# A change to a kernel

A Trainium2 kernel in raw Bass. Each change is traced through the code before it is run; then its result is given, and at the end why.

## The inputs

From the reference program:

~~~python
kernel_name = 'mk_gnn_preln_d1_gnn_r8_884bc8'
~~~

The reference program's inputs, by name, type and shape:

~~~text
x: float32 [12500, 128]
src: int32 [400000]
dst: int32 [400000]
edge_attr_32: float32 [400000, 32]
edge_weight1: float32 [400000, 1]
node_vec1: float32 [12500, 1]
L0_gnn_w_src: float32 [128, 128]
L0_gnn_b_src: float32 [128]
L0_gnn_w_dst: float32 [128, 128]
L0_gnn_fc_w1: float32 [32, 64]
L0_gnn_fc_b1: float32 [64]
L0_gnn_fc_w2: float32 [64, 64]
L0_gnn_fc_b2: float32 [64]
L0_gnn_fc_w3: float32 [64, 128]
L0_gnn_fc_b3: float32 [128]
L0_gnn_w_sep: float32 [128, 256]
L0_gnn_b_sep: float32 [256]
L0_gnn_alpha_dot: float32 [1, 8, 16]
L0_gnn_w_proj: float32 [128, 128]
L0_gnn_b_proj: float32 [128]
~~~

## The kernel

This version passes the check below. Parts that the changes do not touch are left out, as marked.

~~~python
import concourse.bass as bass
from concourse import mybir
from contextlib import ExitStack
P = 128
N, E, C = 12500, 400000, 128
RAD, FC = 32, 64
H, AH = 8, 16
NB = -(-N // P)
CE = 2 * P
REL_W = CE // 2
ROW_W = REL_W + CE
TE = 2 * CE
SUB = TE // P
NT = -(-E // CE)
G = 16
LAG = 30
NI = -(-(NT + NB - 1) // (2 * G)) * 2 * G
NTILE = NI // 2
NG = NTILE // G
TPAD = NI - NB + 1
EPAD = TPAD * CE
NK = NI // P
# ... lines 23 to 26 left out
AW = H * HV
# ... lines 28 to 34 left out
def need(eng, sem, count):
    if isinstance(count, int) and count <= 0:
        return
    eng.wait_ge(sem, count)
def drive(eng, body, total, unroll):
    last = total // unroll - 1
    for j in range(unroll):
        body(0, j)
    with eng.Fori(1, last) as g:
        for j in range(unroll):
            body(g, j)
    for i in range(last * unroll, total):
        body(i // unroll, i % unroll)
def stream(eng, step, last=NG + 2):
    for g in range(last):
        for j in range(G):
            step(g, j)
def gnn_kernel(nc, x, src, dst, edge_attr, edge_weight, w_src, b_src, w_dst, fc_w1, fc_b1, fc_w2, fc_b2,
# ... lines 53 to 57 left out
    def sb(name, shape, dt=f32):
        return ctx.enter_context(nc.sbuf_tensor(name, shape, dt))
# ... lines 60 to 69 left out
    src_s = dram("src_s", (TPAD, CE), i32)
    dst_s = dram("dst_s", (TPAD, CE))
    ea_s = dram("ea_s", (TPAD, CE))
# ... lines 73 to 78 left out
    mask_rows = dram("mask_rows", (NI, CE), bf16)
    pen_rows = dram("pen_rows", (NI + 1, CE), bf16)
# ... lines 81 to 83 left out
    with ctx:
# ... lines 85 to 93 left out
        w1 = sb("w1", [P, 2, P])
# ... lines 95 to 110 left out
        z_ps = ctx.enter_context(nc.psum_tensor("z_ps", [P, 2, 512], f32))
        xT_ps = ctx.enter_context(nc.psum_tensor("xT_ps", [P, 512], f32))
        a_ps = ctx.enter_context(nc.psum_tensor("a_ps", [P, 512], f32))
        v_ps = ctx.enter_context(nc.psum_tensor("v_ps", [P, 512], f32))
        sc_ps = ctx.enter_context(nc.psum_tensor("sc_ps", [P, 512], f32))
        rad_ps = ctx.enter_context(nc.psum_tensor("rad_ps", [P, 2, 512], f32))
        PS = [z_ps[:, 0]] + [v[:, :] for v in (xT_ps, a_ps, v_ps, sc_ps)] + [z_ps[:, 1], rad_ps[:, 0], rad_ps[:, 1]]
# ... lines 118 to 127 left out
        firsts = node_stage.enter_context(nc.sbuf_tensor("firsts", [1, NT - 1], f32))
        s_est = node_stage.enter_context(nc.semaphore("edges_stored"))
        tail = N - (NB - 1) * P
        with ExitStack() as part, nc.Block() as block:
            def tb(name, shape, dt=f32):
                return part.enter_context(nc.sbuf_tensor(name, shape, dt))
            def ts(name):
                return part.enter_context(nc.semaphore(name))
# ... lines 136 to 146 left out
            def _(sp):
                sp.dma_start(dst_in[:, :], dst.rearrange("(p j) -> p j", p=P)).then_inc(s_ein, 16)
                sp.dma_start(firsts_in[:, :], bass.AP(tensor=dst.tensor, offset=dst.offset + CE, ap=[[0, 1], [CE, NT - 1]]),
# ... lines 150 to 205 left out
        with ExitStack() as part, nc.Block() as block:
            def tb(name, shape, dt=f32):
                return part.enter_context(nc.sbuf_tensor(name, shape, dt))
            def ts(name):
                return part.enter_context(nc.semaphore(name))
# ... lines 211 to 229 left out
            for n in range(2):
                for moving in (False, True):
                    tag = f"{n}{int(moving)}"
                    n_digit = 4 if n == 0 else 2
                    loops.append((n, moving, n_digit, n_digit + (5 if moving else 1),
                                  ts("free" + tag), ts("loaded" + tag), ts("vector" + tag), ts("product" + tag),
# ... lines 236 to 368 left out
        with ExitStack() as part, nc.Block() as block:
            def tb(name, shape, dt=f32):
                return part.enter_context(nc.sbuf_tensor(name, shape, dt))
            def ts(name):
                return part.enter_context(nc.semaphore(name))
            S = 7
# ... lines 375 to 405 left out
            src_g = tb("src_g", [P, 2, CE], i32)
            ea_g = tb("ea_g", [P, 2, CE])
            drow = tb("drow", [P, 2, CE + 1])
            chg = tb("chg", [P, 2, CE])
            rel = tb("rel", [P, 2, CE])
            inside = tb("inside", [P, 2, CE])
            src_f = tb("src_f", [P, 2, CE])
            pen = tb("pen", [P, 2, CE], bf16)
            mask = tb("mask", [P, 2, CE], bf16)
            rel_b = tb("rel_b", [P, 2, CE], bf16)
            idx_t = tb("idx_t", [P, 2, CE], i32)
# ... lines 417 to 444 left out
            def _(sp):
                sp.wait_ge(s_wz, 1)
                loads = []
                for i in range(2):
                    cols = slice(FC * i, FC * (i + 1))
                    for r in range(2):
                        loads.append((w1[RAD * (2 * i + r):RAD * (2 * i + r + 1), r, cols], fc_w1))
# ... lines 452 to 500 left out
            def _(pool):
# ... lines 502 to 505 left out
                def gather_rows(k):
# ... lines 507 to 510 left out
                    need(pool, s_row, RS * (k - 1))
                    need(pool, s_out[u], 80 * (k // 2))
                    pool.sem_inc(s_go, 1)
                    at = bass.IndirectOffsetOnAxis(ap=chunk_c[:, k:k + 1], axis=0)
                    pool.indirect_dma_start(drow[:, u, 1:CE + 1], None, dst_s, at).then_inc(s_dg[u], 16)
# ... lines 516 to 522 left out
            def _(dve):
                for t in (w1, w2, adot):
# ... lines 525 to 535 left out
                for n, (a, z) in enumerate(pieces):
                    last = dve.tensor_scalar(below[:, a:z], PS[4 + n][:, 0:z - a], first_node[:, :], None, ALU.is_lt)
                last.then_inc(s_v, 1)
# ... lines 539 to 560 left out
                dve.tensor_scalar(prev_f[:, :], chunk_f[:, :], float(CE), -1.0, ALU.mult, ALU.add).then_inc(s_ci, 1)
# ... lines 562 to 596 left out
                def steering(n):
# ... lines 598 to 600 left out
                    elif n == 1:
                        dve.wait_ge(s_word, 4)
                        dve.tensor_tensor(moves[:, :, :], moves[:, :, :], weights[:, :, :], ALU.mult).then_inc(s_word, 1)
                    elif n == 2:
                        dve.wait_ge(s_word, 5)
                        dve.tensor_reduce(words[:, :], moves[:, :, :], mybir.AxisListType.X, ALU.add).then_inc(s_word, 1)
                    elif n == 3:
                        dve.wait_ge(s_word, 6)
                        dve.tensor_copy(steer[:, :], words[:, :])
                    elif n == 4:
# ... lines 611 to 613 left out
                        for q in range(4):
                            last = dve.tensor_scalar(adot[:, q, H * q:H * (q + 1)], adot_in[:, :], 0.8, None, ALU.mult)
                        last.then_inc(s_sel, 1)
                def src_rows(b):
                    dve.wait_ge(s_mm, b + 1)
                    need(dve, s_nst[b % S], 32 * (b // S))
# ... lines 620 to 623 left out
                def item_steps(k):
                    u = k % 2
                    b = RS * k
                    d = drow[:, u, 1:CE + 1]
                    need(dve, s_out[u], 80 * (k // 2))
                    need(dve, s_turn, k - 1)
# ... lines 630 to 633 left out
                    dve.tensor_tensor(chg[:, u], d, drow[:, u, 0:CE], ALU.not_equal).then_inc(s_row, 1)
# ... lines 635 to 644 left out
                    dve.tensor_reduce(item_rows[:, 1, k:k + 1], chg[:, u, 1:CE], mybir.AxisListType.X, ALU.add).then_inc(s_row, 1)
# ... lines 646 to 652 left out
                def indices(k):
                    u = k % 2
                    dve.wait_ge(s_turn, k + 1)
                    need(dve, s_out[u], 80 * (k // 2))
                    dve.tensor_copy(idx_t[:, u].rearrange("p (i r) -> p i r", r=2),
                                    turned_ps[u][:, 0:CE].rearrange("p (r i) -> p i r", r=2)).then_inc(s_idxd, 1)
                    dve.tensor_copy(rel_tab[:, CE * k:CE * (k + 1)].rearrange("p (i r) -> p i r", r=2),
                                    turned_ps[u][:, CE:2 * CE].rearrange("p (r i) -> p i r", r=2)).then_inc(s_idxd, 1)
# ... lines 661 to 676 left out
                first, inner = (lines[:, n, 0:NI].rearrange("o (t i) -> o t i", i=2) for n in range(2))
# ... lines 678 to 681 left out
                dve.tensor_tensor(rows_b, by_group(inner[:, :, 0]), by_group(first[:, :, 1]), ALU.add).then_inc(s_pens, 1)
# ... lines 683 to 685 left out
                dve.tensor_tensor(rows_f, rows_b, by_group(first[:, :, 0]), ALU.add).then_inc(s_pens, 1)
# ... lines 687 to 689 left out
            def _(act):
# ... lines 691 to 695 left out
                def norm(b):
                    need(act, s_hT, b - 1)
                    act.activation(h[:, b % 2, :], xs[:, b, :], ACT.Relu, bias=shift[:, b:b + 1], scale=rstd[:, b:b + 1]).then_inc(s_h, 1)
                def copy_hT(b):
                    act.wait_ge(s_hT, b + 1)
                    need(act, s_mm, b - 1)
                    act.activation(hT[:, b % 2, :], PS[b % 2][:, 0:C], ACT.Copy).then_inc(s_hTs, 1)
                def first_part(b):
                    act.wait_ge(s_mm, b + 1)
                    need(act, s_nst[b % S], 32 * (b // S))
# ... lines 706 to 721 left out
            def _(pe):
                pe.wait_ge(s_v, 1)
                for n, (a, z) in enumerate(pieces):
                    last = pe.matmul(PS[4 + n][:, 0:z - a], lhsT=ones[0:1, :], rhs=firsts[:, a:z], start=True, stop=True)
                last.then_inc(s_table, 1)
                pe.wait_ge(s_v, 5)
                for n in range(2):
                    for k in range(NK):
                        last = pe.matmul(PS[3][:, NK * n + k:NK * n + k + 1], lhsT=begun[0:NB, P * k + 1 - n:P * (k + 1) + 1 - n], rhs=ones_b[0:NB, 0:1],
                                         start=True, stop=True)
                last.then_inc(s_table, 1)
# ... lines 733 to 737 left out
                def transpose(b):
                    pe.wait_ge(s_h, b + 1)
                    need(pe, s_hTs, b - 1)
                    pe.transpose(PS[b % 2][:, 0:C], h[:, b % 2, :], ident[:, :]).then_inc(s_hT, 1)
                def product(b):
# ... lines 743 to 746 left out
                    need(pe, s_p1, b - 1)
                    pe.matmul(PS[4 + b % 2][:, 0:C], lhsT=hT[:, b % 2, :], rhs=wnode[:, C:2 * C], start=True, stop=True)
                    pe.matmul(PS[2 + b % 2][:, 0:C], lhsT=hT[:, b % 2, :], rhs=wnode[:, 0:C], start=True, stop=True).then_inc(s_mm, 1)
                def turn(k):
                    u = k % 2
                    need(pe, s_idxd, 2 * (k - 1))
# ... lines 753 to 755 left out
                    for r in range(2):
                        last = pe.transpose(turned_ps[u][:, CE + r * P:CE + (r + 1) * P], rel[:, u, r * P:(r + 1) * P], ident[:, :])
                    last.then_inc(s_turn, 1)
                transpose(0)
                transpose(1)
                for b in range(NB):
                    product(b)
# ... lines 763 to 779 left out
        with ExitStack() as part, nc.Block() as block:
            def tb(name, shape, dt=f32):
                return part.enter_context(nc.sbuf_tensor(name, shape, dt))
            def ts(name):
                return part.enter_context(nc.semaphore(name))
            U, R, V = 4, 4, 32
            KS = 21
            AHEAD = U - 1
            UA = 8
            AHEAD_A = UA - 1
            NPAIR = NTILE // 2
            X1, X2, XF = 2 * AW, 2 * AW + 32, 2 * AW + 64
            attr = tb("attr", [P, UA, P])
# ... lines 793 to 798 left out
            h2 = tb("h2", [P, 2 * CE])
            apart = tb("apart", [P, 4, CE])
# ... lines 801 to 826 left out
            s_attr = [ts(f"attr_in{u}") for u in range(UA // 2)]
# ... lines 828 to 832 left out
            s_z1, s_h1, s_z2, s_h2, s_rad, s_rads = ts("z1_done"), ts("h1_done"), ts("z2_done"), ts("h2_done"), ts("rad_done"), ts("rad_scaled")
            s_hotT, s_D, s_xT, s_msg = ts("hotT_done"), ts("dst_rows_done"), ts("xT_done"), ts("message_done")
            s_a, s_sil, s_al, s_v, s_vout = ts("alpha_in_done"), ts("silu_done"), ts("alpha_done"), ts("values_done"), ts("values_copied")
            s_sc, s_hot, s_wv, s_agg, s_run = ts("scores_done"), ts("hot_done"), ts("weighted"), ts("aggregated"), ts("run_done")
# ... lines 837 to 839 left out
            s_apart = ts("places_apart")
            def there(t):
                return not isinstance(t, int) or 0 <= t < NTILE
            def group(n):
                return not isinstance(n, int) or 0 <= n < NG
            def later(g, j, d):
                return g + (j + d) // G, (j + d) % G
# ... lines 847 to 852 left out
            def _(sp):
                at = {}
                to_come = {}
                def steer_to(g, j):
# ... lines 857 to 863 left out
                    for i in range(2):
# ... lines 865 to 867 left out
                        at["block"] = nc.s_assert_within(sp.snap(at["block"]), 0, NB - 1, skip_runtime_bounds_check_because="there are NB blocks")
# ... lines 869 to 872 left out
                def load_attr(g, j, attr_v):
                    t = G * g + j
                    u = t % UA
                    items = steer_to(g, j)
                    if t >= UA and t % 2 == 0:
                        need(sp, s_z1, (t - UA) // 2 + 1)
                    rows = slice(2 * RAD * (j % 2), 2 * RAD * (j % 2 + 1))
                    for i, (c, b) in enumerate(items):
                        sp.dma_start(attr[rows, 2 * (u // 2) + i], attr_v[bass.ds(c, 1)].rearrange("o f e -> (o f) e")).then_inc(s_attr[u // 2], 16)
                    to_come[t] = [b for c, b in items]
                def load(g, j):
# ... lines 884 to 886 left out
                    need(sp, s_D, t - U + 1)
# ... lines 888 to 890 left out
                    if t % 2 == 0:
                        need(sp, s_rads, k - 1)
                        sp.dma_start(rows_bc[:, k % 2].rearrange("p i w -> p (i w)"),
                                     edge_rows.rearrange("(k i) w -> k (i w)", i=4)[bass.ds(k, 1), :].broadcast_to((P, 4 * ROW_W))).then_inc(s_rows[k % 2], 16)
                def load_masks(n):
                    need(sp, s_soft, KS * n - 1)
# ... lines 897 to 905 left out
                def store(g, j):
                    k = (G * g + j) // 2
                    sp.wait_ge(s_run, 4 * k + 4)
                    sp.dma_start(sums[bass.ds(4 * k, 4)].rearrange("i p c -> p i c"),
                                 run[:, 2 * (k % 2):2 * (k % 2) + 2].rearrange("p n i c -> p (n i) c")).then_inc(s_rst[k % 2], 16)
                def stepper(attr_v):
                    def step(g, j):
                        t = G * g + j
                        if there(t + AHEAD_A):
                            load_attr(*later(g, j, AHEAD_A), attr_v)
                        if there(t + AHEAD):
                            load(*later(g, j, AHEAD))
                        if there(t) and j == 1:
                            if not (isinstance(g, int) and g == 0):
                                sp.wait_ge(s_gath[U - 1], 64 * U * g)
                                sp.dma_start(idx[:, 1], idx_rows[bass.ds(2 * g + 1, 1)].rearrange("o p c -> p (o c)")).then_inc(s_idx[1], 16)
                        if there(t) and j == 9 and group(g + 1):
                            sp.wait_ge(s_gath[U - 1], 64 * U * g + 128)
                            sp.dma_start(idx[:, 0], idx_rows[bass.ds(2 * g + 2, 1)].rearrange("o p c -> p (o c)")).then_inc(s_idx[0], 16)
                        if group(g) and j == 14:
                            load_masks(g)
                        if j % 2 == 0 and there(t - LAG - 1):
                            store(*later(g, j, -LAG - 1))
                    for half in range(2):
                        sp.dma_start(idx[:, half], idx_rows[half]).then_inc(s_idx[half], 16)
                    for j in range(AHEAD_A):
                        load_attr(0, j, attr_v)
                        if j < AHEAD:
                            load(0, j)
                    stream(sp, step)
                flag = sp.value_load(unsorted[0:1, 0:1], min_val=0, max_val=1)
                with sp.If(flag == 0):
                    stepper(attr_t)
                with sp.Else():
                    stepper(attr_t_sorted)
                for r in range(2):
                    sp.wait_ge(s_rst[r], 16 * (NPAIR // 2))
            @block.gpsimd
            def _(pool):
                def gather(g, j):
                    t = G * g + j
                    u = j % U
                    if j % 8 == 0:
                        pool.wait_ge(s_idx[j // 8], 16 * g + 16)
                    need(pool, s_xT, t - U + 1)
                    pool.sem_inc(s_go, 1)
                    for s in range(SUB):
                        at = SUB * (j % 8) + s
                        pool.indirect_dma_start(gath[:, u, s], None, msg_src,
                                                bass.IndirectOffsetOnAxis(ap=idx[:, j // 8, at:at + 1], axis=0)).then_inc(s_gath[u], 16)
                stream(pool, gather, NG)
            @block.vector
            def _(dve):
                def soft(n, j):
                    k = KS * n
                    if j == 1:
                        dve.wait_ge(s_sc, 4 * n + 4)
                        dve.wait_ge(s_pm, 160 * n + 160)
                        need(dve, s_wp, n)
                        dve.scalar_tensor_tensor(shifted[:, :], sc_ps[:, :], score_bias[:, :], mask[:, :], ALU.add, ALU.add).then_inc(s_soft, 1)
# ... lines 966 to 976 stand in the diff
                        dve.tensor_tensor(fwd[:, :], fwd[:, :], bwd[:, :], ALU.max).then_inc(s_soft, 1)
                    elif j == 6:
                        dve.wait_ge(s_x1, n + 1)
                        dve.tensor_copy(ends_h[:, :], rad_ps[0:H, 1, X1:X1 + 2 * G]).then_inc(s_soft, 1)
                        dve.wait_ge(s_soft, k + 7)
                        dve.tensor_tensor_scan(carry[:, 1:G + 1], row_pen[:, 0:G], ends_h[:, 0:G], carry[:, 0:1], ALU.add, ALU.max).then_inc(s_soft, 1)
                        dve.tensor_tensor_scan(carry[:, 18:18 + G][:, ::-1], row_pen[:, G:2 * G][:, ::-1], ends_h[:, G:2 * G][:, ::-1],
                                               -BIG, ALU.add, ALU.max).then_inc(s_soft, 1)
                        dve.wait_ge(s_soft, k + 9)
                        dve.tensor_tensor(drop[:, :], carry[:, 0:1], carry[:, 18:19], ALU.subtract).then_inc(s_soft, 1)
                    elif j == 8:
                        dve.wait_ge(s_soft, k + 10)
                        dve.tensor_scalar(drop[:, :], drop[:, :], 0.0, None, ALU.min).then_inc(s_soft, 1)
                        dve.wait_ge(s_x2, n + 1)
                        dve.tensor_tensor(carried[:, :, :], rad_ps[:, 1, X2:X2 + 2 * G].rearrange("p (w n) -> p w n", n=G),
                                          sel[:, :].unsqueeze(1).broadcast_to((P, 2, G)), ALU.mult).then_inc(s_soft, 1)
                        dve.wait_ge(s_soft, k + 12)
                        dve.tensor_reduce(carry_in[:, :], carried[:, :, :], mybir.AxisListType.X, ALU.add).then_inc(s_soft, 1)
                        dve.tensor_copy(carry[:, 0:1], carry[:, G:G + 1]).then_inc(s_soft, 1)
                    elif j == 9:
                        dve.wait_ge(s_soft, k + 14)
                        dve.tensor_tensor_scan(bwd[:, :], pen[:, 0:TE], fwd[:, :], carry_in[:, 0:1], ALU.add, ALU.max).then_inc(s_soft, 1)
                    elif j == 10:
                        dve.wait_ge(s_soft, k + 15)
                        dve.tensor_tensor_scan(fwd[:, :][:, ::-1], pen[:, 1:TE + 1][:, ::-1], bwd[:, :][:, ::-1], carry_in[:, 1:2],
                                               ALU.add, ALU.max).then_inc(s_soft, 1)
                        dve.wait_ge(s_soft, k + 16)
                        dve.tensor_tensor(shifted[:, :], shifted[:, :], fwd[:, :], ALU.subtract).then_inc(s_soft, 1)
                    elif j == 12:
                        dve.wait_ge(s_exp, n + 1)
                        dve.tensor_scalar(drop[:, :], drop[:, :], -1.0, None, ALU.add).then_inc(s_soft, 1)
                        dve.tensor_scalar(drop_hot[:, :], iota_row[0:H, :], rel_first[:, :], None, ALU.is_equal).then_inc(s_soft, 1)
                        dve.wait_ge(s_soft, k + 18)
                        dve.tensor_scalar(drop_w[:, :], ident[0:H, 0:H], drop[:, :], None, ALU.mult).then_inc(s_soft, 1)
                    elif j == 14:
                        dve.wait_ge(s_fp, n + 1)
                        dve.tensor_scalar(factor[:, :], rad_ps[:, 1, XF:XF + H], 1.0, None, ALU.add).then_inc(s_soft, 1)
                def scale_rad(g, j):
                    t = G * g + j
                    k = t // 2
                    dve.wait_ge(s_rad, k + 1)
                    dve.scalar_tensor_tensor(rads[:, j % 4:j % 4 + 2].rearrange("p n (i e) -> p (n i) e", i=2),
                                             rad_ps[:, :, :].rearrange("p n (i e) -> p (n i) e", i=2), b3[:, :],
                                             rows_bc[:, k % 2, :, REL_W:ROW_W], ALU.add, ALU.mult).then_inc(s_rads, 1)
                def mark(g, j):
                    a = G * g + j
                    u = j % 4
                    if a + LAG - 2 >= NTILE:
                        need(dve, s_agg, a - 2)
                    dve.tensor_tensor(hot[:, u:u + 2].rearrange("p n s q -> p (n s) q"), iota_row[:, :].unsqueeze(1).broadcast_to((P, 2 * SUB, P)),
                                      rel_tab[:, bass.ds(SUB * a, 2 * SUB)].unsqueeze(2).broadcast_to((P, 2 * SUB, P)), ALU.is_equal).then_inc(s_hot, 1)
                def weigh(g, j):
                    a = G * g + j
                    u = j % 4
                    if a + LAG - 1 >= NTILE:
                        need(dve, s_agg, a - 2)
                        if j == 0:
                            dve.wait_ge(s_wT, g + 1)
                    slot = G * (g % 2) + j
                    for n in range(2):
                        at = 32 * ((j + n) % 4) + H * (j // 4)
                        last = dve.tensor_tensor(wval[:, u + n], vals[:, slot + n],
                                                 wT[:, :, at:at + H].unsqueeze(3).broadcast_to((P, SUB, H, HV)), ALU.mult)
                    last.then_inc(s_wv, 1)
                def accumulate(g, j):
                    a = G * g + j
                    r = j % R
                    dve.wait_ge(s_agg, a + 1)
                    if j % 2:
                        need(dve, s_run, 2 * a)
                    before = run[:, (j - 1) % R, 1]
                    if j == 0:
                        dve.wait_ge(s_soft, KS * g + KS)
                        dve.tensor_tensor(rescaled[:, :].rearrange("p (h k) -> p h k", h=H), before.rearrange("p (h k) -> p h k", h=H),
                                          factor[:, :].unsqueeze(2).broadcast_to((P, H, HV)), ALU.mult).then_inc(s_clear, 1)
                        dve.wait_ge(s_clear, g + 2)
                        before = rescaled[:, :]
                    if j % 2 == 0:
                        need(dve, s_rst[r // 2], 16 * (4 * g + j // R))
                    dve.scalar_tensor_tensor(run[:, r, 0], before, keep[:, bass.ds(2 * a, 1)], rad_ps[:, j % 2, 0:AW],
                                             ALU.mult, ALU.add).then_inc(s_run, 1)
                    dve.wait_ge(s_run, 2 * a + 1)
                    dve.scalar_tensor_tensor(run[:, r, 1], run[:, r, 0], keep[:, bass.ds(2 * a + 1, 1)], rad_ps[:, j % 2, AW:2 * AW],
                                             ALU.mult, ALU.add).then_inc(s_run, 1)
                def step(g, j):
# ... lines 1062 to 1084 stand in the diff
                dve.wait_ge(s_clear, 1)
                scale_rad(0, 0)
                stream(dve, step)
            @block.scalar
            def _(act):
                def first(k):
                    act.wait_ge(s_z1, k + 1)
                    act.activation(h1[:, :, :, :].rearrange("p i r e -> p r i e"), z_ps[:, 0, :].rearrange("p (r i e) -> p r i e", r=2, i=2),
                                   ACT.Silu, bias=b1[:, :]).then_inc(s_h1, 1)
# ... lines 1094 to 1106 stand in the diff
                    act.wait_ge(s_v, t + 1)
                    act.activation(vals[:, G * (g % 2) + j, :, :, 0:AH], v_ps[:, :].rearrange("p (s h k) -> p s h k", s=SUB, h=H), ACT.Copy).then_inc(s_vout, 1)
                def step(g, j):
# ... lines 1110 to 1121 stand in the diff
                        act.activation(wT[:, :, :].rearrange("p s n -> p (s n)"), v_ps[:, :], ACT.Copy).then_inc(s_wT, 1)
# ... lines 1123 to 1154 stand in the diff
                    last.then_inc(s_rad, 1)
                def dst_part(g, j):
                    t = G * g + j
                    if j % 2 == 0:
                        pe.wait_ge(s_hotT, t // 2 + 1)
                    for i in range(2):
                        cols = slice(CE * i, CE * (i + 1))
                        for n in range(PARTS):
                            last = pe.matmul(xT_ps[:, cols], lhsT=win[:, j % U, i, n], rhs=hotT[:, j % 4, cols],
                                             start=(i == 0 and n == 0), stop=False, skip_group_check=True)
                    last.then_inc(s_D, 1)
                def aggregate(g, j):
                    a = G * g + j
                    if j % 2 == 0:
                        pe.wait_ge(s_wv, a // 2 + 1)
                    for i in range(2):
                        for r in range(2):
                            s = 2 * i + r
                            last = pe.matmul(rad_ps[:, j % 2, AW * i:AW * (i + 1)], lhsT=hot[:, j % 4, s], rhs=wval[:, j % 4, s].rearrange("p h k -> p (h k)"),
                                             start=(r == 0), stop=(r == 1))
                    last.then_inc(s_agg, 1)
                def scores(g, w):
                    pe.wait_ge(s_al, G * g + 4 * w + 4)
                    if w == 0:
                        need(pe, s_soft, KS * (g - 1) + 1)
                    for a in range(4):
                        last = pe.matmul(sc_ps[32 * a:32 * a + 32, :], lhsT=adot[:, w], rhs=sil[:, (4 * w + a) % 8], start=(w == 0), stop=(w == 3),
                                         tile_position=(0, 32 * a), skip_group_check=True)
                    last.then_inc(s_sc, 1)
                def soft(n, j):
                    if j == 6:
                        pe.wait_ge(s_soft, KS * n + 5)
                        pe.matmul(rad_ps[0:H, 1, X1:X1 + 2 * G], lhsT=head_of[:, :], rhs=ends[:, :], start=True, stop=True).then_inc(s_x1, 1)
                    elif j == 8:
                        pe.wait_ge(s_soft, KS * n + 9)
                        pe.matmul(rad_ps[:, 1, X2:X2 + G], lhsT=head_of_t[:, :], rhs=carry[:, 0:G], start=True, stop=True)
                        pe.matmul(rad_ps[:, 1, X2 + G:X2 + 2 * G], lhsT=head_of_t[:, :], rhs=carry[:, 19:19 + G], start=True, stop=True).then_inc(s_x2, 1)
                    elif j == 12:
                        pe.wait_ge(s_exp, n + 1)
                        need(pe, s_vout, min(G * (n + 1) + j, NTILE))
                        for s in range(SUB):
                            last = pe.transpose(v_ps[:, s * P:(s + 1) * P], shifted[:, s * P:(s + 1) * P], ident[:, :])
                        last.then_inc(s_wp, 1)
                    elif j == 14:
                        pe.wait_ge(s_soft, KS * n + 20)
                        pe.matmul(rad_ps[:, 1, XF:XF + H], lhsT=drop_hot[:, :], rhs=drop_w[:, :], start=True, stop=True).then_inc(s_fp, 1)
                def small_read(n, j):
                    if j in (7, 9, 15):
                        pe.wait_ge(s_soft, KS * n + {7: 7, 9: 12, 15: KS}[j])
                def step(g, j):
# ... lines 1205 to 1217 stand in the diff
                        aggregate(*later(g, j, -LAG))
                    if group(g - 1) and j in (6, 8, 14):
                        soft(g - 1, j)
                    if j % 4 == 0 and there(t - 1):
                        scores(g if j else g - 1, j // 4 - 1 if j else 3)
                    if group(g - 1) and j == 12:
                        soft(g - 1, j)
# ... lines 1225 to 1256 stand in the diff
            def tb(name, shape, dt=f32):
                return part.enter_context(nc.sbuf_tensor(name, shape, dt))
            def ts(name):
                return part.enter_context(nc.semaphore(name))
            S, NP, CH = 7, NB // 2, 14
            tail = N - (NB - 1) * P
            rows_x = tb("rows_x", [P, NB, C])
            agg = tb("agg", [P, S, 2, H, HV])
            den, share = tb("den", [P, S, 2, H]), tb("share", [P, S, 2])
            mean, meanT = tb("mean", [P, S, 2, C]), tb("meanT", [P, S, 2, C])
            bias_in, bias_t, bias_out, shared = tb("bias_in", [P, H, AH]), tb("bias_t", [P, P]), tb("bias_out", [P, C]), tb("shared", [P, 2, 2, C])
            s_in = [ts(f"sums_in{u}") for u in range(S)]
            s_x = [ts(f"rows_in{n}") for n in range(3)]
            s_inv, s_mean, s_xb = ts("reciprocal_steps"), ts("mean_steps"), ts("rows_biased")
            s_T, s_Ts, s_mm, s_fin = ts("meanT_done"), ts("meanT_copied"), ts("projected"), ts("out_ready")
            s_bias, s_bw, s_out = ts("biases_added"), ts("bias_projected"), ts("out_stored")
            def load_x(eng, c):
                if c < NB // CH - 1:
                    eng.dma_start(rows_x[:, CH * c:CH * (c + 1)], x[P * CH * c:P * CH * (c + 1), :].rearrange("(b p) c -> p b c", p=P)).then_inc(s_x[c % 3], 16)
                else:
                    eng.dma_start(rows_x[:, CH * c:NB - 1], x[P * CH * c:P * (NB - 1), :].rearrange("(b p) c -> p b c", p=P)).then_inc(s_x[c % 3], 16)
                    eng.dma_start(rows_x[0:tail, NB - 1], x[P * (NB - 1):N, :]).then_inc(s_x[c % 3], 16)
            def load_sums(eng, q, i):
                u = q % S
                last = eng.value_load(last_item[0:1, 2 * q + i:2 * q + i + 1], min_val=0, max_val=NI - 1)
                need(eng, s_mean, 2 * (q - S + 1))
                eng.dma_start(agg[:, u, i].rearrange("p h k -> p (h k)"), sums[bass.ds(last, 1)].rearrange("o p c -> p (o c)")).then_inc(s_in[u], 16)
            @block.sync
            def _(sp):
                def store(c):
                    sp.wait_ge(s_fin, CH // 2 * (c + 1))
                    if c < NB // CH - 1:
                        sp.dma_start(out[P * CH * c:P * CH * (c + 1), :].rearrange("(b p) c -> p b c", p=P), rows_x[:, CH * c:CH * (c + 1)]).then_inc(s_out, 16)
                    else:
                        sp.dma_start(out[P * CH * c:P * (NB - 1), :].rearrange("(b p) c -> p b c", p=P), rows_x[:, CH * c:NB - 1]).then_inc(s_out, 16)
                        sp.dma_start(out[P * (NB - 1):N, :], rows_x[0:tail, NB - 1]).then_inc(s_out, 16)
                for q in range(NP):
                    load_sums(sp, q, 0)
                    if q == 1:
                        load_x(sp, 0)
                    if q % S == S - 2 and q > S:
                        store(q // S - 1)
                store(NB // CH - 1)
                sp.wait_ge(s_out, 16 * (NB // CH + 1))
            @block.gpsimd
            def _(pool):
                pool.wait_ge(s_bw, 5)
                for q in range(NP):
                    pair = rows_x[:, 2 * q:2 * q + 2]
                    pool.wait_ge(s_mean, 2 * q + 2)
                    pool.tensor_tensor(shared[:, q % 2], bias_out[:, :].unsqueeze(1).broadcast_to((P, 2, C)),
                                       share[:, q % S].unsqueeze(2).broadcast_to((P, 2, C)), ALU.mult).then_inc(s_bias, 1)
                    pool.wait_ge(s_bias, 2 * q + 1)
                    pool.wait_ge(s_xb, q // (CH // 2) + 1)
                    pool.tensor_tensor(pair, pair, shared[:, q % 2], ALU.add).then_inc(s_bias, 1)
            @block.vector
            def _(dve):
                dve.memset(rows_x[:, NB - 1], 0.0).then_inc(s_bw, 1)
                dve.tensor_copy(bias_in[:, :, :], bval[:, :, 1, :]).then_inc(s_bw, 1)
# ... lines 1316 to 1327 left out
                def divide(q):
                    u = q % S
                    dve.wait_ge(s_inv, inverse_at(q))
                    need(dve, s_T, q - S + 1)
                    dve.tensor_tensor(mean[:, u].rearrange("p i (h k) -> p (i h) k", h=H), agg[:, u, :, :, 0:AH].rearrange("p i h k -> p (i h) k"),
                                      den[:, u].rearrange("p i h -> p (i h)").unsqueeze(2).broadcast_to((P, 2 * H, AH)), ALU.mult).then_inc(s_mean, 1)
                    need(dve, s_bias, 2 * (q - S) + 1)
# ... lines 1335 to 1359 left out
            def _(act):
# ... lines 1361 to 1364 left out
                for q in range(NP):
# ... lines 1366 to 1368 left out
                    if q % (CH // 2) == 0 and c < NB // CH:
                        need(act, s_xb, c - 2)
                        load_x(act, c)
                    act.wait_ge(s_T, q + 1)
                    need(act, s_mm, q - S + 1)
                    act.activation(meanT[:, q % S].rearrange("p i c -> p (i c)"), PS[q % 2][:, 0:2 * P], ACT.Copy).then_inc(s_Ts, 1)
            @block.tensor
            def _(pe):
# ... lines 1377 to 1380 left out
                def turn(q):
                    pe.wait_ge(s_mean, 2 * q + 1)
                    need(pe, s_Ts, q if q > 1 else 0)
                    for i in range(2):
                        last = pe.transpose(PS[q % 2][:, i * P:(i + 1) * P], mean[:, q % S, i], ident[:, :])
                    last.then_inc(s_T, 1)
                def project(q):
                    pe.wait_ge(s_Ts, q + 2)
                    need(pe, s_fin, q - 1)
                    for i in range(2):
                        last = pe.matmul(PS[2 + q % 2][:, i * C:(i + 1) * C], lhsT=meanT[:, q % S, i], rhs=wproj[:, :], start=True, stop=True)
                    last.then_inc(s_mm, 1)
# ... lines 1393 to 1422 left out
~~~

## The check

Each version is built for the chip and then run in the instruction-level simulator with its race detector on. The run must end, and the outputs must be finite and agree with the reference within bounds. A version can fail by a data race, a semaphore race, a deadlock, NaN or inf, wrong values, a read of memory that it has not written, or a refusal by the build. The simulator fills memory that was never written with NaN and refuses most reads of bytes that still belong to an earlier tile. The race detector takes semaphore waits and drains, with what follows from them, as order. Queue order serves between TensorE's matmuls and transposes, except in the row-tile case below; on another engine it does not order a compute instruction's write after an earlier compute instruction's read, whatever the distance. It also counts as data races, when nothing orders them, two engines on one PSUM bank and 32-partition quadrant, reads included; two matmuls from different row tiles of one tiling mode into one bank and quadrant; and two Pool instructions in which different Q7 cores both read or both write the same 16 partitions, the cores being counted from each operand's start partition. A wait on an engine's compute instruction covers its earlier compute instructions. Most reads of SBUF or PSUM bytes last written under another tensor's name are refused, padding included.

## Change 1, to the kernel above

~~~diff
--- before.py
+++ after.py
@@ -966,11 +966,11 @@
                     elif j == 2:
                         dve.wait_ge(s_soft, k + 1)
                         dve.tensor_tensor_scan(fwd[:, :], pen[:, 0:TE], shifted[:, :], -BIG, ALU.add, ALU.max).then_inc(s_soft, 1)
-                    elif j == 3:
+                    elif j == 4:
                         dve.tensor_tensor_scan(bwd[:, :][:, ::-1], pen[:, 1:TE + 1][:, ::-1], shifted[:, :][:, ::-1], -BIG, ALU.add, ALU.max).then_inc(s_soft, 1)
                         dve.wait_ge(s_soft, k + 2)
                         dve.tensor_scalar(ends[:, 0:G], sel[:, :], fwd[:, TE - 1:TE], None, ALU.mult).then_inc(s_soft, 1)
-                    elif j == 4:
+                    elif j == 5:
                         dve.wait_ge(s_soft, k + 4)
                         dve.tensor_scalar(ends[:, G:2 * G], sel[:, :], bwd[:, 0:1], None, ALU.mult).then_inc(s_soft, 1)
                         dve.wait_ge(s_soft, k + 5)
@@ -1062,23 +1062,30 @@
                     t = G * g + j
                     if there(t):
                         dve.wait_ge(s_xT, t + 1)
+                        if j % 2 == 0:
+                            dve.wait_ge(s_rads, t // 2 + 1)
                         dve.tensor_tensor(msgT[:, j % 2], xT_ps[:, :], rads[:, j % 4], ALU.mult).then_inc(s_msg, 1)
                     if group(g - 1) and j == 14:
                         soft(g - 1, j)
-                    if there(t - LAG):
-                        accumulate(*later(g, j, -LAG))
                     if j % 2 == 0:
                         if there(t + 2 - LAG):
                             mark(*later(g, j, 2 - LAG))
-                    elif there(t + 1 - LAG):
-                        weigh(*later(g, j, 1 - LAG))
-                    if group(g - 1) and j != 14:
-                        soft(g - 1, j)
+                        if there(t - LAG):
+                            accumulate(*later(g, j, -LAG))
+                        if group(g - 1) and j != 14:
+                            soft(g - 1, j)
+                    else:
+                        if there(t - LAG):
+                            accumulate(*later(g, j, -LAG))
+                        if there(t + 1 - LAG):
+                            weigh(*later(g, j, 1 - LAG))
+                        if there(t + 1):
+                            scale_rad(*later(g, j, 1))
                     if there(t):
                         dve.wait_ge(s_sil, t + 1)
                         dve.scalar_tensor_tensor(sil[:, j % 8], a_ps[:, :], 0.25, sil[:, j % 8], ALU.mult, ALU.add).then_inc(s_al, 1)
-                        if j % 2 and there(t + 1):
-                            scale_rad(*later(g, j, 1))
+                    if j % 2 and group(g - 1):
+                        soft(g - 1, j)
                 dve.memset(vals[:, :, :, :, AH], 1.0)
                 dve.memset(run[:, R - 1, 1], 0.0)
                 dve.memset(carry[:, :], -BIG).then_inc(s_clear, 1)
@@ -1094,13 +1101,12 @@
                 def second(k):
                     act.wait_ge(s_z2, k + 1)
                     act.activation(h2[:, :], z_ps[:, 1, :], ACT.Silu, bias=b2[:, :]).then_inc(s_h2, 1)
-                def prepare_hotT(g, j):
-                    t = G * g + j
-                    k = t // 2
+                def measure(g, j):
+                    k = (G * g + j) // 2
                     act.wait_ge(s_rows[k % 2], 80 * (k // 2) + 80)
                     act.activation(apart[:, :, :], rows_bc[:, k % 2, :, 0:REL_W].bitcast(bf16), ACT.Square, bias=row_below[:, :]).then_inc(s_apart, 1)
-                    act.wait_ge(s_apart, k + 2)
-                    need(act, s_D, t - 2)
+                def prepare_hotT(g, j):
+                    act.wait_ge(s_apart, (G * g + j) // 2 + 2)
                     act.activation(hotT[:, j % 4:j % 4 + 2].rearrange("p n (i e) -> p (n i) e", i=2), apart[:, :, :], ACT.Relu, bias=1.0, scale=-1.0).then_inc(s_hotT, 1)
                 def copy_values(g, j):
                     t = G * g + j
@@ -1110,12 +1116,9 @@
                     t = G * g + j
                     if there(t - 1):
                         copy_values(*later(g, j, -1))
-                    if there(t) and j % 2 == 0:
-                        k = t // 2
-                        if k + 1 < NPAIR:
-                            second(k + 1)
-                        if k + 2 < NPAIR:
-                            first(k + 2)
+                    if j % 2 and there(t + 1):
+                        second((t + 1) // 2)
+                        prepare_hotT(*later(g, j, 1))
                     if group(g - 1) and j == 12:
                         n = g - 1
                         act.wait_ge(s_wp, n + 1)
@@ -1123,32 +1126,38 @@
                     if there(t):
                         act.wait_ge(s_a, t + 1)
                         act.activation(sil[:, j % 8], a_ps[:, :], ACT.Silu, bias=ba[:, :]).then_inc(s_sil, 1)
+                    if j % 2 and there(t + 3):
+                        first((t + 3) // 2)
                     if group(g - 1) and j == 11:
                         n = g - 1
                         act.wait_ge(s_soft, KS * n + 17)
                         act.activation(shifted[:, :], shifted[:, :], ACT.Exp)
                         act.activation(drop[:, :], drop[:, :], ACT.Exp).then_inc(s_exp, 1)
-                    if there(t) and j % 2 == 0 and there(t + 2):
-                        prepare_hotT(*later(g, j, 2))
+                    if j % 2 == 0 and there(t + 2):
+                        measure(*later(g, j, 2))
                 act.activation(row_below[:, :], row_number[:, :], ACT.Copy, scale=-1.0).then_inc(s_apart, 1)
                 act.wait_ge(s_apart, 1)
+                measure(0, 0)
+                prepare_hotT(0, 0)
                 first(0)
                 second(0)
                 first(1)
-                prepare_hotT(0, 0)
                 stream(act, step)
             @block.tensor
             def _(pe):
-                def z1(k):
+                def z1(k, r):
                     u = k % (UA // 2)
-                    pe.wait_ge(s_attr[u], 64 * (k // (UA // 2)) + 64)
-                    for r in range(2):
-                        last = pe.matmul(z_ps[:, 0, CE * r:CE * (r + 1)], lhsT=w1[:, r], rhs=attr[:, 2 * u:2 * u + 2].rearrange("p i e -> p (i e)"),
-                                         start=True, stop=True)
-                    last.then_inc(s_z1, 1)
+                    if r == 0:
+                        pe.wait_ge(s_attr[u], 64 * (k // (UA // 2)) + 64)
+                        need(pe, s_h1, k)
+                    product = pe.matmul(z_ps[:, 0, CE * r:CE * (r + 1)], lhsT=w1[:, r], rhs=attr[:, 2 * u:2 * u + 2].rearrange("p i e -> p (i e)"),
+                                        start=True, stop=True)
+                    if r:
+                        product.then_inc(s_z1, 1)
                 def z2(k):
                     pe.matmul(z_ps[:, 1, :], lhsT=w2[:, :], rhs=h1[:, :, :, :].rearrange("p i r e -> p (i r e)"), start=True, stop=True).then_inc(s_z2, 1)
                 def radial(k):
+                    pe.wait_ge(s_h2, k + 1)
                     for n in range(2):
                         rows = slice(FC * n, FC * (n + 1))
                         last = pe.matmul(rad_ps[:, n, :], lhsT=w3[rows, :], rhs=h2[rows, :], start=True, stop=True, tile_position=(FC * n, 0))
@@ -1205,13 +1214,15 @@
                     t = G * g + j
                     q = j % 2
                     if there(t):
-                        if j % 2 == 0:
-                            pe.wait_ge(s_rads, t // 2 + 1)
                         pe.wait_ge(s_gath[j % U], 64 * (4 * g + j // U) + 64)
                         for s in range(SUB):
                             last = pe.matmul(xT_ps[:, s * P:(s + 1) * P], lhsT=gath[:, j % U, s], rhs=ident[:, :], is_transpose=True,
                                              start=False, stop=True, skip_group_check=True)
                         last.then_inc(s_xT, 1)
+                        if there(t // 2 * 2 + 4):
+                            z1(t // 2 + 2, q)
+                        if q == 0:
+                            pe.wait_ge(s_rads, t // 2 + 1)
                     if group(g - 1):
                         small_read(g - 1, j)
                     if there(t - LAG):
@@ -1225,32 +1236,25 @@
                     if there(t):
                         pe.wait_ge(s_msg, t + 1)
                         pe.matmul(a_ps[:, :], lhsT=wa[:, :], rhs=msgT[:, q], start=True, stop=True).then_inc(s_a, 1)
+                        if q and there(t + 1):
+                            need(pe, s_run, 2 * (t - LAG) + 2)
+                            radial((t + 1) // 2)
                         need(pe, s_vout, t)
                         if group(g - 1) and j == 12:
                             pe.wait_ge(s_wT, g)
                         for s in range(SUB):
                             last = pe.matmul(v_ps[:, s * P:(s + 1) * P], lhsT=msgT[:, q, s * P:(s + 1) * P], rhs=wv[:, :], start=True, stop=True)
                         last.then_inc(s_v, 1)
-                        if q:
-                            k = t // 2
-                            need(pe, s_run, 2 * (t - LAG) + 2)
-                            if k + 1 < NPAIR:
-                                radial(k + 1)
-                            if k + 2 < NPAIR:
-                                z2(k + 2)
-                            if k + 3 < NPAIR:
-                                z1(k + 3)
+                        if q == 0 and there(t + 2):
+                            z2(t // 2 + 1)
                         if there(t + 1):
                             dst_part(*later(g, j, 1))
-                z1(0)
-                pe.wait_ge(s_h1, 1)
+                for r in range(2):
+                    z1(0, r)
+                z1(1, 0)
                 z2(0)
-                z1(1)
-                pe.wait_ge(s_h2, 1)
+                z1(1, 1)
                 radial(0)
-                pe.wait_ge(s_h1, 2)
-                z2(1)
-                z1(2)
                 dst_part(0, 0)
                 stream(pe, step)
         with ExitStack() as part, nc.Block() as block:
~~~

### Trace

1. The diff, hunk by hunk.
 - DVE `soft`: the `bwd` scan and first `ends` half move from j 3 to 4; the second half and the `fwd` max move from 4 to 5.
 - DVE `step`: a new `s_rads` wait before the message; `mark` goes before `accumulate`; `scale_rad` goes before the `s_sil` wait; odd-step `soft` goes last.
 - ACT: `prepare_hotT` is split into `measure` (writes `apart`) and `prepare_hotT`; `need(act, s_D, t - 2)` is dropped.
 - ACT `step` and prologue: `second`, `first`, `prepare_hotT` and `measure` get new places.
 - PE `z1` is split into halves r=0,1 with `need(pe, s_h1, k)`; `radial` waits `s_h2`.
 - PE `step`: `s_rads` is waited after xT; z1 halves follow xT; `radial` comes before v; `z2` runs on even steps. The prologue is rewritten. No tensor or shape changes.

2. Counts of `s_soft` in a group: j=1 gives 1, j=2 gives 2, j=4 gives 3 and 4, j=5 gives 5 and 6, j=6 gives 7 to 10, j=8 gives 11 to 14, j=9 gives 15, j=10 gives 16 and 17, j=12 gives 18 to 20, j=14 gives 21. The order of increments is unchanged, so constants such as `KS * n + 5` still mean the same instruction. PE's `soft` at j=6 needs 5, which DVE gives at the end of step 5. That needs only `s_sil` of step 5, which PE feeds in step 5. No cycle there. The scan at j=4 reads `shifted`, covered by the `k + 1` wait at j=2.

3. PE prologue: z1(0,0), z1(0,1), then z1(1,0) waits `s_h1` ≥ 1, then z2(0), z1(1,1), radial(0). z2 has no wait of its own; does z2(0) see h1? The wait in z1(1,0) stands before it, so yes. ACT: first(0) needs s_z1=1; second(0) needs z2(0); first(1) needs s_z1=2, raised by z1(1,1) after z2(0), so overwriting `h1` follows z2(0)'s read. It closes.

4. Steady state at even t: z1(t/2+2, 0) waits s_h1 ≥ t/2+2, that is first(t/2+1), issued in ACT step t-1. Later in that PE step z2(t/2+1) reads the same h1. At t=0: s_h1 ≥ 2, first(1), prologue; good.
 At the end, t=NTILE-4: `there(t // 2 * 2 + 4)` is false, so z1's wait vanishes, yet z2(NPAIR-1) still runs. Is first(NPAIR-1) ordered? It is in ACT step NTILE-5 (`first((t + 3) // 2)`). PE runs `need(pe, s_vout, t)` before z2; count NTILE-4 comes from `copy_values` of tile NTILE-5, at the head of ACT step NTILE-4, after that `first`. A wait on an engine's compute instruction covers its earlier compute instructions, so it is ordered.

5. `h1` and `h2` reuse. first(k) in ACT step 2k-3 waits s_z1 ≥ k+1, z1(k,1) in PE step 2k-3, after z2(k-1) in step 2k-4. second(k) waits z2(k) in PE step 2k-2, after radial(k-1) in step 2k-3. z2(k) overwrites `z_ps[:, 1]` after radial(k-1)'s `s_h2` ≥ k. z1(k,0) overwrites `z_ps[:, 0]` after s_h1 ≥ k, and its other half follows on the same queue. The two z halves are 512 fp32 each, separate banks by the Trainium skill's PSUM page (2 KiB per bank).

6. `prepare_hotT` lost its `s_D` wait. Pair k writes slots 2k%4, last read by `dst_part` of tiles 2k-4 and 2k-3. The latter is issued in PE step 2k-4. ACT runs prepare(k) in step 2k-1 right after second(k), whose wait is on z2(k) in PE step 2k-2. Both reads are covered.

7. `apart` is one buffer, and ACT queue order does not protect a read from a later write. measure(k+1) in ACT step 2k comes after `act.wait_ge(s_a, t + 1)`; PE's a(2k) follows dst_part(2k), which waited `s_hotT` ≥ k+1, the completion of prepare(k). At t=0, dst_part(0,0) is in the PE prologue. Ordered. For the counts, row_below gives 1 and measure(0) gives 2; prepare(0) waits 0+2. Pair k waits k+2, raised by measure(k).

8. `rows_bc` has two slots. Its reload waits `s_rads` ≥ k-1, scale_rad(k-2). Does that imply measure(k-2) has read? scale_rad follows radial(k-2), which waits s_h2 ≥ k-1; second(k-2) comes after measure(k-2) on ACT, one step later. Yes. The same chain carries measure's `s_rows` wait to scale_rad's own read, pair 0 included.

9. `rads` and the message. Tile t reads what scale_rad wrote in step t-1; the new even wait `s_rads` ≥ t/2+1 covers both tiles of the pair. Overwriting slots read at t-4 and t-3: in step t-2 DVE waited `s_sil`, which follows a(t-2), which follows `s_msg` t-1. Ordered.

10. The `rad_ps` banks. radial in odd step t writes both: accumulate(t-LAG) is done by the `s_run` wait; the earlier scale_rad was seen at the even `s_rads` wait. Soft's reads of bank 1 at 6, 8 and 14 are met by `small_read` at 7, 9 and 15, before the odd aggregate. PE's aggregate and soft in an even step follow the `s_rads` wait, which still stands before them; only xT and z1, in other banks, moved ahead of it. The two row tiles of radial go to different banks.

11. `mark` now precedes accumulate, hence precedes its `s_agg` wait. For a=t+2-LAG the slots were read by aggregates a-4 and a-3; a-3 is in PE step t-1, before xT(t), and DVE has waited `s_xT` t+1. For t ≥ NTILE the guard `a + LAG - 2 >= NTILE` is true exactly, and `need(dve, s_agg, a - 2)` covers it.
 Even accumulate has no `s_run` wait: aggregate(a) waits `s_wv`, the weigh of step t-1, which still follows accumulate(a-1). Its `s_agg` wait carries that order, in the tail too.

12. Deadlock, odd t: DVE now blocks in scale_rad before reading `s_sil`. radial needs a(t) (msg already sent), `s_run` (accumulate earlier in the step) and s_h2. second((t+1)/2) heads ACT step t after copy_values(t-1); its z2 ran in PE step t-1. ACT's j=11 wait on soft 17 is met in DVE step 10. At j=12, DVE waits `s_exp` from ACT step 11, PE's transposes need `s_vout` from the head of ACT step 12, and ACT then takes `s_wp`. No cycle. The SP loads for measure are issued by SP step t, ahead of that step's `store`.

13. Remaining: PE overwrites `a_ps` only after `s_msg` t+1, which follows the DVE update of tile t-1. `wT` is rewritten at ACT step 12 after aggregate's `s_wv` wait for the last weigh, and read at DVE step 13 after `s_sil` of step 12.

14. No fault found. The riskiest access is z2(NPAIR-1) reading `h1` where z1's wait is gone; `need(pe, s_vout, t)` closes it. The single `apart` buffer is next, closed by the `s_a` wait. The forecast is a pass.

Verdict before the run: it passes the check (chance of passing: 88 in 100).

### Result

The version passed the check. It also gave the right result on a Trainium2 chip.

## Why change 1 passed

A near version failed with a data race:

~~~text
RaceCondition: Single-core race (core 0)
READ(rads) without proper synchronization with prior op WRITE(rads) which is DVE instruction #591, but this READ is only synchronized with DVE instructions through #590.
[cut]
~~~

From that version to this one:

~~~diff
--- before.py
+++ after.py
@@ -1063,4 +1063,6 @@
                     if there(t):
                         dve.wait_ge(s_xT, t + 1)
+                        if j % 2 == 0:
+                            dve.wait_ge(s_rads, t // 2 + 1)
                         dve.tensor_tensor(msgT[:, j % 2], xT_ps[:, :], rads[:, j % 4], ALU.mult).then_inc(s_msg, 1)
                     if group(g - 1) and j == 14:
@@ -1174,5 +1176,4 @@
                     a = G * g + j
                     if j % 2 == 0:
-                        need(pe, s_rads, min(a + LAG, NTILE - 1) // 2 + 1 if isinstance(a, int) else (a + LAG) // 2 + 1)
                         pe.wait_ge(s_wv, a // 2 + 1)
                     for i in range(2):
@@ -1221,4 +1222,6 @@
                         if there(t // 2 * 2 + 4):
                             z1(t // 2 + 2, q)
+                        if q == 0:
+                            pe.wait_ge(s_rads, t // 2 + 1)
                     if group(g - 1):
                         small_read(g - 1, j)
~~~

The easiest break was the message's read of `rads`. Before the change, PE waited `s_rads` at even j before its xT transposes, so DVE's `dve.wait_ge(s_xT, t + 1)` also ordered the read after `scale_rad`. The change moves PE's wait behind `s_xT`'s increment, so `s_xT` no longer carries that order. DVE's own `dve.wait_ge(s_rads, t // 2 + 1)` restores it: `scale_rad` of pair k raises `s_rads` to k+1. The odd tile of the pair reads under the same even-step wait.

The near version lacked that DVE wait. Its PE wait sat in `aggregate`, after xT. The run reports `READ(rads)` against DVE #591, ordered only through #590. The message does not name the reader; the pair is likely the message multiply and `scale_rad`, the only printed reader and writer of `rads`. PE's wait inside `step` stands after xT and cannot order this read.

The rule is in the check: waits and drains make order. The Trainium skill's VectorE page agrees: the per-op DRAIN does not make a same-engine read after write safe. It says one intervening DVE op removed the stale read it measured; the detector grants no such order. The near version is not run on a chip.

The trace in hindsight. Step 9 decided it, by naming the new even wait.

Step 9, "Tile t reads what scale_rad wrote in step t-1", is false for odd t: `scale_rad` runs only in odd steps, so an odd tile reads data written in step t-2, and tiles 0 and 1 read the prologue's `scale_rad(0, 0)`. The wait still covers both.

Step 2, "That needs only `s_sil` of step 5", is false: DVE step 5 also waits `s_xT`, `s_agg`, `s_rad` through `scale_rad`, `s_run` and `s_soft`. PE's step 5 or earlier work supplies the first three, so no cycle follows.

Step 11, "Even accumulate has no `s_run` wait", is false as written: every `accumulate` runs `dve.wait_ge(s_run, 2 * a + 1)` between its two updates. What an even one lacks is the leading `need(dve, s_run, 2 * a)` for the previous tile's result, and the `s_agg` chain that the step gives carries that order.

The run settles the doubts of steps 4 and 7 for the simulator: `z2(NPAIR-1)` reading `h1`, and the single `apart` buffer.

To carry over. When a wait on one engine is moved behind an increment that another engine waits on, list every read or write that relied on that increment to carry the order, including the waiting engine's read of its own earlier write, and check that a wait or an explicit drain, or what follows from them, still orders it.
